# A change to a kernel

A Trainium2 kernel in raw Bass. Each change is traced through the code before it is run; then its result is given, and at the end why.

## The inputs

The reference program's inputs, by name, type and shape:

~~~text
x: float32 [1, 256, 1024]
ctx_4096: float32 [1, 4096, 1024]
L0_xattn_Wq: float32 [1024, 4096]
L0_xattn_Wk: float32 [1024, 512]
L0_xattn_Wv: float32 [1024, 512]
L0_xattn_Wo: float32 [4096, 1024]
L0_attn_qkv_w: float32 [12288, 1024]
L0_attn_out_w: float32 [1024, 4096]
L0_attn_gate_w: float32 [4096, 1024]
L0_attn_norm_w: float32 [4096]
L0_ffn_A: float32 [4, 16, 1024]
L0_ffn_B: float32 [4, 1024, 16]
L0_ffn_Wr: float32 [4, 1024]
~~~

## The kernel

This version passes the check below. Parts that the changes do not touch are left out, as marked.

~~~python
from contextlib import ExitStack
import numpy as np
import concourse.bass as bass
from concourse import mybir
F32 = mybir.dt.float32
F32R = mybir.dt.float32r
ALU = mybir.AluOpType
ACT = mybir.ActivationFunctionType
AX = mybir.AxisListType
# ... lines 10 to 15 stand in the diff
KV = CTX + TOK
KVT = KV // P
HEADS = 32
D = 128
KVH = 4
GROUP = HEADS // KVH
SCALE = 1.0 / float(np.sqrt(D))
EPS = 1e-5
BANK = 512
# ... lines 25 to 27 left out
PAIRS = HEADS // 2
# ... lines 29 to 34 left out
class Alloc:
# ... lines 36 to 39 left out
    def ps(self, name, shape, dt=F32):
        return self.ctx.enter_context(self.nc.psum_tensor(self.prefix + name, shape, dt))
    def sem(self, name):
        return self.ctx.enter_context(self.nc.semaphore(self.prefix + name))
def f32(ap):
    return ap.bitcast(F32)
def carve(region, col, *shape):
    names = "abcd"[:len(shape)]
    return region[:, col:col + int(np.prod(shape))].rearrange(
        f"p ({' '.join(names)}) -> p {' '.join(names)}", **dict(zip(names, shape)))
# ... lines 50 to 60 left out
def piece_columns(i):
    return slice(2 * P * ENDS[i - 1] if i else 0, 2 * P * ENDS[i])
# ... lines 63 to 66 left out
def keep_clock(pe, out, w, m, count):
    for _ in range(count):
        pe.matmul(out, w, m, start=True, stop=True)
class LayerNorm:
    def __init__(self, a, x_sb, h, turned, hT_hi, hT_lo, ident):
        self.x_sb, self.h, self.turned = x_sb, h, turned
        self.hT_hi, self.hT_lo, self.ident = hT_hi, hT_lo, ident
        self.stats = a.sb("ln_stats", [P, QT, 2, 6])
        self.mv = a.sb("ln_mv", [P, QT, 2])
        self.ve = a.sb("ln_ve", [P, QT])
# ... lines 77 to 80 left out
        self.small = [a.sem(f"ln_small{t}") for t in range(QT)]
        self.root_ready = a.sem("ln_root_ready")
        self.h_ready = a.sem("ln_h_ready")
        self.turned_ready = a.sem("ln_turned_ready")
        self.hi_ready = a.sem("ln_hi_ready")
        self.lo_ready = a.sem("ln_lo_ready")
    def dve_stats(self, dve, t, half):
        dve.bn_stats(self.stats[:, t, half, :], self.x_sb[:, t, half * 512:(half + 1) * 512]).then_inc(self.small[t], 1)
    def dve_variance(self, dve, t):
        one = slice(t, t + 1)
# ... lines 91 to 93 left out
        dve.tensor_scalar(self.ve[:, one], self.mv[:, t, 1:2], EPS, None, ALU.add).then_inc(self.small[t], 1)
    def dve_rows(self, dve, t):
        one = slice(t, t + 1)
        dve.wait_ge(self.root_ready, t + 1)
        dve.reciprocal(self.r0[:, one], self.root[:, one]).then_inc(self.small[t], 1)
        dve.wait_ge(self.small[t], 5)
        dve.tensor_tensor(self.t0[:, one], self.r0[:, one], self.r0[:, one], ALU.mult).then_inc(self.small[t], 1)
        dve.wait_ge(self.small[t], 6)
        dve.tensor_tensor(self.t0[:, one], self.t0[:, one], self.ve[:, one], ALU.mult).then_inc(self.small[t], 1)
        dve.wait_ge(self.small[t], 7)
        dve.tensor_scalar(self.t0[:, one], self.t0[:, one], -0.5, 1.5, ALU.mult, ALU.add).then_inc(self.small[t], 1)
        dve.wait_ge(self.small[t], 8)
        dve.tensor_tensor(self.rstd[:, one], self.r0[:, one], self.t0[:, one], ALU.mult).then_inc(self.small[t], 1)
        dve.wait_ge(self.small[t], 9)
        dve.tensor_scalar(self.h[:, t, :], self.x_sb[:, t, :], self.mv[:, t, 0:1], self.rstd[:, one],
                          ALU.subtract, ALU.mult).then_inc(self.h_ready, 1)
    def act_root(self, act, t):
        act.wait_ge(self.small[t], 4)
        act.activation(self.root[:, t:t + 1], self.ve[:, t:t + 1], ACT.Sqrt).then_inc(self.root_ready, 1)
# ... lines 113 to 131 stand in the diff
        w_raw = a.sb("w_raw", [P, KT, KVH * D])
        wk_hi = a.sb("wk_hi", [P, KT, KVH * D], F32R)
        wk_lo = a.sb("wk_lo", [P, KT, KVH * D], F32R)
        wv_hi = a.sb("wv_hi", [P, KT, KVH * D], F32R)
        wv_lo = a.sb("wv_lo", [P, KT, KVH * D], F32R)
        c_raw = carve(shared.f, 0, KT, CCHUNK)
        c_hi = [carve(shared.r[0], 0, KT, CCHUNK), a.sb("c_hi1", [P, KT, CCHUNK], F32R)]
        c_lo = [carve(shared.r[1], 0, KT, CCHUNK), a.sb("c_lo1", [P, KT, CCHUNK], F32R)]
        k_hi = a.sb("k_hi", [P, 2, CCHUNK], F32R)
        k_lo = a.sb("k_lo", [P, 2, CCHUNK], F32R)
        v_out = carve(shared.stage, 0, KVH, CCHUNK // P, D)
# ... lines 143 to 149 stand in the diff
        w_lo_ready = a.sem("w_lo_ready")
        c0_hi_ready = a.sem("c0_hi_ready")
        c0_lo_ready = a.sem("c0_lo_ready")
        c_in = a.sem("c_in")
        c_hi_ready = a.sem("c_hi_ready")
        c_lo_ready = a.sem("c_lo_ready")
# ... lines 156 to 170 left out
        def split_query(sp, m, load=True):
            if m is not None:
                sp.wait_ge(wq_hi_ready, m)
                sp.dma_start(wq_drams[0][bass.ds(m - 1, 1)].rearrange("h p k d -> p (h k) d"), f32(hT_hi[:, :, :])).then_inc(wq_stored, 16)
                sp.wait_ge(wq_lo_ready, m)
                sp.dma_start(wq_drams[1][bass.ds(m - 1, 1)].rearrange("h p k d -> p (h k) d"), f32(hT_lo[:, :, :])).then_inc(wq_stored, 16)
# ... lines 177 to 194 left out
        def _(sp):
# ... lines 196 to 221 left out
            for region, dram in zip(shared.first_weight, wq_drams):
# ... lines 223 to 225 left out
            for i in range(FIRST):
                for region, dram in zip(shared.r, k_drams):
# ... lines 228 to 230 left out
        def copy_keys(act, c, n):
            for g in range(KVH):
                act.wait_ge(k_ready, KVH * c + g + 1)
                act.wait_ge(k_stored[g % 2], 64 * c + 32 * (g // 2) + 32)
                act.activation(k_hi[:, g % 2, 0:n], k_ps[:, g, 0:n], ACT.Copy).then_inc(k_hi_ready, 1)
        def next_hi(act, c, par):
            act.wait_ge(c_in, 16 * (c + 1))
            act.wait_ge(v_ready, VT * c)
            act.activation(c_hi[par][:, :, :], c_raw[:, :, :], ACT.Copy).then_inc(c_hi_ready, 1)
        @block.scalar
        def _(act):
            for k in range(KT):
                act.wait_ge(tile_in[k], 32)
                act.activation(wk_hi[:, k, :], w_raw[:, k, :], ACT.Copy).then_inc(w_hi_ready, 1)
                act.activation(c_hi[0][:, k, :], c_raw[:, k, :], ACT.Copy).then_inc(c0_hi_ready, 1)
            for k in range(KT):
                act.wait_ge(tile_in[k], 48)
                act.activation(wv_hi[:, k, :], w_raw[:, k, :], ACT.Copy).then_inc(w_hi_ready, 1)
            act.wait_ge(c_in, 16)
            act.activation(c_hi[1][:, :, :], c_raw[:, :, :], ACT.Copy).then_inc(c_hi_ready, 1)
            copy_keys(act, 0, CCHUNK)
            for t in range(QT):
                ln.act_root(act, t)
            with act.Fori(0, NCHUNK // 2 - 1) as i:
                for par in range(2):
                    c = 2 * i + 1 + par
                    next_hi(act, c, par)
# ... lines 258 to 264 stand in the diff
            for m in range(PAIRS):
                pool.wait_ge(wq_in, 16 * m + 16)
                pool.wait_ge(wq_stored, 32 * m + 32)
                pool.tensor_copy(hT_hi[:, :, :], wq_raw).then_inc(wq_hi_ready, 1)
                pool.wait_ge(wq_hi_ready, m + 1)
                pool.tensor_tensor(hT_lo[:, :, :], wq_raw, f32(hT_hi[:, :, :]), ALU.subtract).then_inc(wq_lo_ready, 1)
        def copy_values(dve, c, tiles, t0=0):
# ... lines 272 to 275 left out
        def copy_low_keys(dve, c, n):
            for g in range(KVH):
                dve.wait_ge(k_hi_ready, KVH * c + g + 1)
                dve.tensor_tensor(k_lo[:, g % 2, 0:n], k_ps[:, g, 0:n], f32(k_hi[:, g % 2, 0:n]),
                                  ALU.subtract).then_inc(k_copied, 1)
        def split_low(dve, c, par):
            dve.wait_ge(c_hi_ready, c)
            dve.tensor_tensor(c_lo[par][:, :, :], c_raw[:, :, :], f32(c_hi[par][:, :, :]),
                              ALU.subtract).then_inc(c_lo_ready, 1)
        @block.vector
        def _(dve):
            dve.sem_inc(v_copied, VT)
            dve.sem_inc(k_copied, KVH)
            for k in range(KT):
                dve.wait_ge(w_hi_ready, k + 1)
                dve.tensor_tensor(wk_lo[:, k, :], w_raw[:, k, :], f32(wk_hi[:, k, :]), ALU.subtract).then_inc(w_lo_ready, 1)
                dve.wait_ge(c0_hi_ready, k + 1)
                dve.tensor_tensor(c_lo[0][:, k, :], c_raw[:, k, :], f32(c_hi[0][:, k, :]), ALU.subtract).then_inc(c0_lo_ready, 1)
            for k in range(KT):
                dve.wait_ge(w_hi_ready, KT + k + 1)
                dve.tensor_tensor(wv_lo[:, k, :], w_raw[:, k, :], f32(wv_hi[:, k, :]), ALU.subtract).then_inc(w_lo_ready, 1)
# ... lines 297 to 300 left out
            for t in range(QT):
                for half in range(2):
                    ln.dve_stats(dve, t, half)
                ln.dve_variance(dve, t)
                ln.dve_rows(dve, t)
            copy_values(dve, 0, VT)
            with dve.Fori(0, NCHUNK // 2 - 1) as i:
                for par in range(2):
                    c = 2 * i + 1 + par
                    split_low(dve, c + 1, par)
                    copy_low_keys(dve, c, CCHUNK)
# ... lines 312 to 318 stand in the diff
        def keys(pe, c, hi, lo, n):
            for g in range(KVH):
                pe.wait_ge(k_copied, KVH * c + g + 1)
                for k in range(KT):
                    w = slice(g * D, (g + 1) * D)
                    last = three_pass(pe, k_ps[:, g, 0:n], wk_hi[:, k, w], wk_lo[:, k, w],
                                      hi[:, k, 0:n], lo[:, k, 0:n], k == 0, k == KT - 1)
                last.then_inc(k_ready, 1)
        def values(pe, c, hi, lo, tiles, t0=0):
            for t in range(t0, tiles):
                pe.wait_ge(v_copied, VT * c + t + 1)
                for k in range(KT):
                    s = slice(t * P, (t + 1) * P)
# ... lines 332 to 335 left out
        def _(pe):
            keep_clock(pe, v_ps[:, 0, 0:P], ones[:, :], ident[:, :], 12)
            for k in range(KT):
                pe.wait_ge(c0_lo_ready, k + 1)
                pe.wait_ge(w_lo_ready, k + 1)
                for g in range(KVH):
                    w = slice(g * D, (g + 1) * D)
                    last = three_pass(pe, k_ps[:, g, :], wk_hi[:, k, w], wk_lo[:, k, w],
# ... lines 344 to 352 left out
                    keys(pe, c, c_hi[1 - par], c_lo[1 - par], CCHUNK)
                    values(pe, c, c_hi[1 - par], c_lo[1 - par], VT)
            pe.wait_ge(c_lo_ready, NCHUNK - 1)
            keys(pe, NCHUNK - 1, c_hi[1], c_lo[1], CCHUNK)
            values(pe, NCHUNK - 1, c_hi[1], c_lo[1], 1)
            pe.wait_ge(k_copied, KVH * (NCHUNK + 1))
# ... lines 359 to 365 stand in the diff
KEEP = 3
def piece_of(j):
    return next(i for i, end in enumerate(ENDS) if j < end)
def starts_piece(j):
    return j == 0 or j in ENDS
def cross_attention(nc, wq_drams, k_drams, v_dram, hT_hi, hT_lo, ident, ones, oT_dram, shared, proj, last_pair):
    with ExitStack() as ctx:
# ... lines 373 to 389 left out
        s_ps = a.ps("s_ps", [P, 4, BANK])
        o_ps = a.ps("o_ps", [P, W])
        r_ps = a.ps("r_ps", [P, W])
        t_ps = a.ps("t_ps", [P, W])
        q_ps = a.ps("q_ps", [P, 2, TOK])
# ... lines 395 to 417 left out
        o_stored = proj.stored
# ... lines 419 to 429 left out
        def load_weight(sp, m, first=False):
            if not first:
                sp.wait_ge(q_done, m)
            for tile, dram in zip((w_hi, w_lo), wq_drams):
                sp.dma_start(f32(tile[:, :, :]), dram[bass.ds(m, 1)].rearrange("h p k d -> p (h k) d")).then_inc(w_in, 16)
        def load_keys(sp, g, i):
            at = piece_columns(i)
            for region, dram in zip(shared.r, k_drams):
# ... lines 438 to 444 left out
        def sync_slot(sp, n, u, g, first=False, last=False):
# ... lines 446 to 448 left out
            if not has_next:
# ... lines 450 to 453 left out
                for step in range(2):
                    proj.load(sp, step, step)
# ... lines 456 to 479 left out
        def act_query(act, m, par):
            act.wait_ge(q_done, m + 1)
            act.activation(qT_hi[:, par, :], q_ps[:, :, :].rearrange("p h n -> p (h n)"), ACT.Copy).then_inc(q_hi_ready, 1)
        def act_row(act, n, b, j, first=False):
# ... lines 484 to 486 left out
            act.activation(rows[j], s_ps[:, 2 * b:2 * b + 2, :], ACT.Copy).then_inc(row_ready, 1)
# ... lines 488 to 503 left out
        def act_output(act, n, first):
# ... lines 505 to 507 left out
            act.activation(o_raw[:, :], o_ps[:, :], ACT.Copy).then_inc(o_copied, 1)
        def act_slot(act, n, u, g, first=False, last=False):
            has_prev, has_next, has_query = flags(u, first, last)
            for j in range(J):
# ... lines 512 to 519 left out
                if not has_next and j == 9:
                    proj.high(act, 0, 0)
# ... lines 522 to 525 left out
        def _(act):
# ... lines 527 to 535 left out
            act.activation(o_out, o_ps[:, :], ACT.Copy).then_inc(o_copied, 1)
            act.wait_ge(sum_spread, PAIRS)
            act.activation(last_pair.sums, t_ps[:, :], ACT.Copy).then_inc(last_pair.copied, 1)
        def pool_add(pool, n, j, first=False):
            pool.wait_ge(exp_done, J * n + j + 1)
            if j == 1:
                if not first:
                    pool.wait_ge(sum_ready, n)
                pool.tensor_tensor(sums[:, :, :], probs[0], probs[1], ALU.add).then_inc(added, 1)
            else:
                pool.wait_ge(added, (J - 1) * n + j - 1)
                pool.tensor_tensor(sums[:, :, :], sums[:, :, :], probs[j % KEEP], ALU.add).then_inc(added, 1)
        def pool_sum(pool, n, first):
# ... lines 549 to 551 left out
            pool.tensor_tensor(sum_row[:, :], sums[:, 0, :], sums[:, 1, :], ALU.add).then_inc(sum_ready, 1)
        def pool_output(pool, n, par, count):
            pool.wait_ge(o_copied, n + 1)
            pool.wait_ge(inverse_ready, 4 * n + 8)
            pool.wait_ge(o_stored[1 - par], count)
            pool.tensor_tensor(o_out, o_raw[:, :], inverse[:, :], ALU.mult).then_inc(o_ready, 1)
        def pool_slot(pool, n, u, g, first=False, last=False):
            has_prev, has_next, has_query = flags(u, first, last)
            for j in range(1, J):
                if has_next:
                    pool_add(pool, n, j, not has_prev)
                elif j % 2:
                    pool.wait_ge(exp_done, J * n + j + 1)
                    if j == 1:
                        pool.wait_ge(sum_ready, n)
                        pool.tensor_tensor(sums[:, :, :], probs[0], probs[1], ALU.add).then_inc(added, 1)
                    else:
                        pool.wait_ge(added, (J - 1) * n + j // 2)
                        pool.tensor_tensor(sums[:, :, :], sums[:, :, :], probs[j % KEEP], ALU.add).then_inc(added, 1)
# ... lines 571 to 578 left out
        def dve_query(dve, m, par):
            dve.wait_ge(q_hi_ready, m + 1)
            dve.tensor_tensor(qT_lo[:, par, :], q_ps[:, :, :].rearrange("p h n -> p (h n)"), f32(qT_hi[:, par, :]),
                              ALU.subtract).then_inc(q_lo_ready, 1)
# ... lines 583 to 606 left out
        def dve_shift(dve, n, j):
            dve.wait_ge(row_ready, J * n + j + 1)
            dve.wait_ge(spread, n + 1)
            dve.tensor_tensor(rows[j], rows[j], r_ps[:, :].unsqueeze(1).to_broadcast([P, 2, W]), ALU.subtract).then_inc(shifted, 1)
        def dve_inverse(dve, n, c):
            at = slice(c * P, (c + 1) * P)
# ... lines 613 to 616 left out
        def dve_add_last(dve, n, j):
# ... lines 618 to 620 left out
            else:
                dve.wait_ge(added_last, j // 2 - 1)
                dve.tensor_tensor(peak[:, :, :], peak[:, :, :], probs[j % KEEP], ALU.add).then_inc(added_last, 1)
        def dve_slot(dve, n, u, g, first=False, last=False):
            has_prev, has_next, has_query = flags(u, first, last)
            for j in range(J):
# ... lines 627 to 638 left out
                if not has_next and j == 11:
                    proj.low(dve, 0, 0)
# ... lines 641 to 654 left out
        def pe_query(pe, m, i0, i1, first_weight=None):
# ... lines 656 to 661 left out
            for i in range(i0, i1):
                h, k = i // KT, i % KT
                at = slice(h * D, (h + 1) * D)
                last = three_pass(pe, q_ps[:, h, :], hi[:, k, at], lo[:, k, at], hT_hi[:, k, :], hT_lo[:, k, :],
# ... lines 666 to 668 left out
        def pe_scores(pe, n, par, b, j, keys, first=False):
# ... lines 670 to 675 left out
            for t in range(2):
                at = slice((2 * j + t) * P, (2 * j + t + 1) * P)
# ... lines 678 to 680 left out
        def pe_peak(pe, n, first=False):
# ... lines 682 to 684 left out
            for b in range(W // P):
                at = slice(b * P, (b + 1) * P)
                last = pe.transpose(t_ps[:, at], peak[:, 0, at], ident[:, :])
            last.then_inc(peak_turned, 1)
        def pe_spread(pe, n, first=False):
# ... lines 690 to 692 left out
            for b in range(W // P):
                last = pe.matmul(r_ps[:, b * P:(b + 1) * P], max_q[:, b:b + 1].to_broadcast([P, P]), ident[:, :],
                                 start=True, stop=True)
            last.then_inc(spread, 1)
        def pe_values(pe, n, j, values, first):
# ... lines 698 to 702 left out
            for t in range(2):
                at = slice((2 * j + t) * P, (2 * j + t + 1) * P)
# ... lines 705 to 707 left out
        def pe_sums(pe, n):
            pe.wait_ge(sum_ready, n + 1)
            pe.wait_ge(max_ready, n + 2)
            pe.matmul(t_ps[:, :], ones[:, :], sum_row[:, :], start=True, stop=True).then_inc(sum_spread, 1)
        def pe_sums_last(pe):
# ... lines 713 to 715 left out
            pieces = [part[:, t, :] for part in (sums, peak) for t in range(2)]
            for i, part in enumerate(pieces):
                last = pe.matmul(t_ps[:, :], ones[:, :], part, start=i == 0, stop=i == len(pieces) - 1)
# ... lines 719 to 747 left out
            pe_query(pe, 2, 0, FILL)
            pe_spread(pe, 0, True)
            pe_query(pe, 2, FILL, 2 * KT)
            slots(pe, pe_slot)
            pe_sums_last(pe)
HP = 2
# ... lines 754 to 759 stand in the diff
        self.w_raw = [raw[:, i] for i in range(2)]
        self.s_raw = [s_raw[:, i] for i in range(2)]
        self.w_hi, self.w_lo, self.s_hi, self.s_lo = [[tile] for tile in even]
        self.step_in = [a.sem(f"step_in{i}") for i in range(2)]
        self.stored = [a.sem(f"stored{i}") for i in range(2)]
        self.hi_ready = a.sem("hi_ready")
        self.lo_ready = a.sem("lo_ready")
    def set_odd(self, odd):
        for tiles, tile in zip((self.w_hi, self.w_lo, self.s_hi, self.s_lo), odd):
            tiles.append(tile)
    def load(self, sp, s, par):
        sp.dma_start(self.w_raw[par], self.w[bass.ds(HP * s, HP)].rearrange("h p n -> p h n")).then_inc(self.step_in[par], 16)
        sp.dma_start(self.s_raw[par], self.srcT_dram[bass.ds(HP * s, HP)].rearrange("h p n -> p h n")).then_inc(self.step_in[par], 16)
    def high(self, act, s, par):
        act.wait_ge(self.step_in[par], 16 * (s - par) + 32)
        act.activation(self.s_hi[par], self.s_raw[par], ACT.Copy).then_inc(self.hi_ready, 1)
        for h in range(HP):
            act.activation(self.w_hi[par][:, h, :], self.w_raw[par][:, h, :], ACT.Copy).then_inc(self.hi_ready, 1)
    def low(self, eng, s, par):
        eng.wait_ge(self.hi_ready, SPLITS * s + 1)
        eng.tensor_tensor(self.s_lo[par], self.s_raw[par], f32(self.s_hi[par]), ALU.subtract).then_inc(self.lo_ready, 1)
        for h in range(HP):
            eng.wait_ge(self.hi_ready, SPLITS * s + 2 + h)
            eng.tensor_tensor(self.w_lo[par][:, h, :], self.w_raw[par][:, h, :], f32(self.w_hi[par][:, h, :]),
                              ALU.subtract).then_inc(self.lo_ready, 1)
def project_out(nc, name, proj, x_sb, h, hT_hi, hT_lo, ident, stores, prefetch, prefetches,
                norm=None, meanwhile=None, quarters=None, last_pair=None):
# ... lines 787 to 793 stand in the diff
        root = a.sb("root", [P, QT])
        t0 = a.sb("t0", [P, QT])
        r0 = a.sb("r0", [P, QT])
        summed = a.sem("summed")
        small = a.sem("small")
        root_ready = a.sem("root_ready")
        mm_done = a.sem("mm_done")
# ... lines 801 to 803 left out
        def load(sp, s, par):
            sp.wait_ge(proj.lo_ready, SPLITS * (s - 1))
            proj.load(sp, s, par)
        @block.sync
        def _(sp):
# ... lines 809 to 814 left out
            with sp.Fori(1 + prefetches, STEPS // 2 - 1) as i:
                for par in range(2):
                    load(sp, 2 * i + par, par)
            for sem, count in zip(proj.stored, stores):
                if count:
                    sp.wait_ge(sem, 16 * (count + 1))
            for par in range(2):
                load(sp, STEPS - 2 + par, par)
# ... lines 823 to 827 left out
        def _(act):
            proj.high(act, 1, 1)
            if norm is not None:
                act.wait_ge(small, 1)
                act.activation(root[:, :], ve[:, :], ACT.Sqrt).then_inc(root_ready, 1)
            def split(i, par):
                act.wait_ge(mm_done, 2 * i + par - 1)
                proj.high(act, 2 * i + par, par)
            if quarters is None:
                with act.Fori(1, STEPS // 2) as i:
                    for par in range(2):
                        split(i, par)
            else:
                for s in range(2, STEPS):
                    split(s // 2, s % 2)
                    if FIRST_QUARTER <= s < FIRST_QUARTER + 8:
# ... lines 844 to 856 stand in the diff
                dve.tensor_tensor(t0[:, :], r0[:, :], r0[:, :], ALU.mult).then_inc(small, 1)
                dve.wait_ge(small, 3)
                dve.tensor_tensor(t0[:, :], t0[:, :], ve[:, :], ALU.mult).then_inc(small, 1)
                dve.wait_ge(small, 4)
                dve.tensor_scalar(t0[:, :], t0[:, :], -0.5, 1.5, ALU.mult, ALU.add).then_inc(small, 1)
                dve.wait_ge(small, 5)
                dve.tensor_tensor(row_scale[:, :], r0[:, :], t0[:, :], ALU.mult).then_inc(small, 1)
            if quarters is None:
                with dve.Fori(1, STEPS // 2) as i:
                    for par in range(2):
                        proj.low(dve, 2 * i + par, par)
            else:
                for s in range(2, STEPS):
                    proj.low(dve, s, s % 2)
# ... lines 871 to 878 left out
            for t in range(QT):
                for half in range(2):
                    n = 2 * t + half
                    dve.wait_ge(y_ready, n + 1)
                    x = x_sb[:, t, half * BANK:(half + 1) * BANK]
                    if norm is None:
                        dve.tensor_tensor(x, y_ps[:, t, half, :], x, ALU.add).then_inc(x_ready, 1)
                    else:
                        dve.scalar_tensor_tensor(out=x, in0=y_ps[:, t, half, :], scalar=row_scale[:, t:t + 1],
# ... lines 888 to 898 stand in the diff
                              proj.w_hi[par][:, h, col], proj.w_lo[par][:, h, col], first, last)
        def step(pe, s, par, first=False):
            pe.wait_ge(proj.lo_ready, SPLITS * (s + 1))
            for h in range(HP):
                for t in range(QT):
                    for b in range(2):
                        last = part(pe, par, h, t, b, first and h == 0, False)
            last.then_inc(mm_done, 1)
        @block.tensor
        def _(pe):
            if norm is not None:
# ... lines 910 to 916 stand in the diff
            step(pe, 1, 1)
# ... lines 918 to 932 stand in the diff
                keep_clock(pe, y_ps[:, 0, 0, :], proj.s_hi[1][:, 0, 0:P], proj.w_hi[1][:, 0, 0:BANK], 9)
class LastPair:
    def __init__(self, a, shared, oT_dram, stored):
        self.out, self.oT_dram, self.stored = shared.out, oT_dram, stored
        self.sums = shared.stage[:, 0:W]
        self.inverse = shared.stage[:, W:2 * W]
# ... lines 939 to 941 left out
    def dve_inverse(self, dve, c):
        at = slice(c * P, (c + 1) * P)
        dve.wait_ge(self.copied, 1)
        dve.reciprocal(self.inverse[:, at], self.sums[:, at]).then_inc(self.inverted, 1)
    def dve_output(self, dve):
        out = self.out[:, :, :].rearrange("p h n -> p (h n)")
        dve.wait_ge(self.inverted, W // P)
        dve.tensor_tensor(out, out, self.inverse, ALU.mult).then_inc(self.ready, 1)
    def store(self, sp):
        sp.wait_ge(self.ready, 1)
        sp.dma_start(self.oT_dram[HEADS - 2:HEADS].rearrange("h p n -> p h n"), self.out[:, :, :]).then_inc(self.stored, 16)
class PairWeights:
    def __init__(self, a, w_qk, w_gv):
# ... lines 955 to 959 left out
        self.hi_ready = [a.sem(f"hi_ready{i}") for i in range(2)]
        self.lo_ready = [a.sem(f"lo_ready{i}") for i in range(2)]
        self.quarter_hi = a.sem("quarter_hi")
        self.quarter_lo = a.sem("quarter_lo")
    def load(self, sp, part, p):
        sp.dma_start(self.raw[part][:, :, :], self.w[part][bass.ds(p, 1)].rearrange("h p k n -> p (h k) n")).then_inc(self.arrived[part], 16)
    def load_half(self, sp, part, half):
        at = slice(half * KT // 2, (half + 1) * KT // 2)
        sp.dma_start(self.raw[part][:, at, :], self.w[part][0, :, at, :]).then_inc(self.arrived[part], 16)
    def first_hi(self, act, i):
        part, at = i // 4, slice(i % 4 * KT // 4, (i % 4 + 1) * KT // 4)
        act.wait_ge(self.arrived[part], 32)
        act.activation(self.hi[part][:, at, :], self.raw[part][:, at, :],
                       ACT.Copy).then_inc(self.hi_ready[part] if i % 4 == 3 else self.quarter_hi, 1)
    def first_lo(self, dve, i):
        part, at = i // 4, slice(i % 4 * KT // 4, (i % 4 + 1) * KT // 4)
        if i % 4 == 3:
            dve.wait_ge(self.hi_ready[part], 1)
        else:
            dve.wait_ge(self.quarter_hi, 3 * part + i % 4 + 1)
        dve.tensor_tensor(self.lo[part][:, at, :], self.raw[part][:, at, :], f32(self.hi[part][:, at, :]),
                          ALU.subtract).then_inc(self.lo_ready[part] if i % 4 == 3 else self.quarter_lo, 1)
def linear_attention(nc, weights, decay, norm_w, hT_hi, hT_lo, zT_dram, square_sum, proj, shared):
    with ExitStack() as ctx:
        a = Alloc(nc, ctx, "la_")
        w_hi, w_lo, raw = weights.hi, weights.lo, weights.raw
        norm = a.sb("norm", [P, HEADS])
# ... lines 987 to 1001 left out
        qk_ps = a.ps("qk_ps", [P, 2, 2, TOK])
        g_ps = a.ps("g_ps", [P, 2, TOK])
        v_ps = a.ps("v_ps", [P, QT, 2 * D])
        a_ps = a.ps("a_ps", [P, 2, QT, TOK])
        o_ps = a.ps("o_ps", [P, 2, TOK])
        norm_in = a.sem("norm_in")
        w_in, w_hi_ready, w_lo_ready = weights.arrived, weights.hi_ready, weights.lo_ready
# ... lines 1009 to 1029 left out
        z_stored = proj.stored[0]
        zeroed = a.sem("zeroed")
        block = ctx.enter_context(nc.Block())
        parts = ((0, slice(0, TOK)), (1, slice(P, TOK)))
# ... lines 1034 to 1039 left out
        def _(sp):
# ... lines 1041 to 1043 left out
            for part in range(2):
                sp.wait_ge(w_lo_ready[part], 1)
                weights.load(sp, part, 1)
# ... lines 1047 to 1056 left out
            sp.wait_ge(qk_ready, HEADS)
            sp.wait_ge(z_stored, 16 * (PAIRS - 1))
            for step in range(2):
                proj.load(sp, step, step)
# ... lines 1061 to 1063 left out
        def _(pool):
            pool.memset(square_sum[:, :, :], 0.0).then_inc(sq_added, 1)
# ... lines 1066 to 1068 left out
            def add_squares(p):
                pool.wait_ge(sq_ready, p + 2)
                pool.wait_ge(sq_added, p + 1)
                pool.tensor_tensor(square_sum[:, :, :], square_sum[:, :, :], squares[:, :, :], ALU.add).then_inc(sq_added, 1)
            with pool.Fori(0, PAIRS - 1) as p:
                add_squares(p)
            proj.low(pool, 0, 0)
            add_squares(PAIRS - 1)
        def act_split(act, part, p):
            act.wait_ge(w_in[part], 16 * (p + 2))
            act.activation(w_hi[part][:, :, :], raw[part][:, :, :], ACT.Copy).then_inc(w_hi_ready[part], 1)
        def act_qk(act, p):
# ... lines 1081 to 1083 left out
            for h in range(2):
                act.wait_ge(qk_done, 2 * p + h + 1)
                act.activation(qk_hi[:, h, :, :], qk[:, h, :, :], ACT.Copy).then_inc(qk_hi_ready, 1)
        def act_v(act, p):
# ... lines 1088 to 1090 left out
            act.activation(v_hi[:, :, :], v[:, :, :], ACT.Copy).then_inc(v_hi_ready, 1)
# ... lines 1092 to 1095 left out
        def act_decayed(act, p):
            for h in range(2):
                act.wait_ge(m_ready, 4 * p + 2 * h + 2)
                for jt, at in parts:
                    act.activation(m_hi[:, h, jt, at], m[:, h, jt, at], ACT.Copy).then_inc(m_hi_ready, 1)
# ... lines 1101 to 1104 left out
        def act_pair(act, p, prefetch):
# ... lines 1106 to 1113 left out
            else:
                proj.high(act, 0, 0)
# ... lines 1116 to 1130 left out
        def dve_split(dve, part, p):
            dve.wait_ge(w_hi_ready[part], p + 1)
            dve.tensor_tensor(w_lo[part][:, :, :], raw[part][:, :, :], f32(w_hi[part][:, :, :]),
                              ALU.subtract).then_inc(w_lo_ready[part], 1)
        def dve_qk(dve, p):
            for h in range(2):
                dve.wait_ge(qk_sig, 2 * p + h + 1)
                dve.tensor_tensor(qk[:, h, :, :], qk_ps[:, h, :, :], sig_qk[:, h, :, :], ALU.mult).then_inc(qk_done, 1)
            for h in range(2):
                dve.wait_ge(qk_hi_ready, 2 * p + h + 1)
                dve.tensor_tensor(qk_lo[:, h, :, :], qk[:, h, :, :], f32(qk_hi[:, h, :, :]), ALU.subtract).then_inc(qk_lo_ready, 1)
        def dve_v(dve, p):
            dve.wait_ge(v_sig, p + 1)
            dve.tensor_tensor(v[:, :, :], v_ps[:, :, :], sig_v[:, :, :], ALU.mult).then_inc(v_done, 1)
            dve.wait_ge(v_hi_ready, p + 1)
            dve.tensor_tensor(v_lo[:, :, :], v[:, :, :], f32(v_hi[:, :, :]), ALU.subtract).then_inc(v_lo_ready, 1)
        def dve_decayed(dve, p):
            dve.wait_ge(dec_in, 16 * (p + 1))
            for h in range(2):
                dve.wait_ge(a_ready, 2 * p + h + 1)
                for jt, at in parts:
                    dve.tensor_tensor(m[:, h, jt, at], a_ps[:, h, jt, at], dec[:, h, 0:TOK - jt * P], ALU.mult).then_inc(m_ready, 1)
            for h in range(2):
                dve.wait_ge(m_hi_ready, 4 * p + 2 * h + 2)
                for jt, at in parts:
                    dve.tensor_tensor(m_lo[:, h, jt, at], m[:, h, jt, at], f32(m_hi[:, h, jt, at]), ALU.subtract).then_inc(m_lo_ready, 1)
        def dve_z(dve, p):
# ... lines 1158 to 1160 left out
            for h in range(2):
                dve.scalar_tensor_tensor(out=z[:, h, :], in0=gate[:, h, :], scalar=norm[:, bass.ds(2 * p + h, 1)],
                                         in1=o_ps[:, h, :], op0=ALU.mult, op1=ALU.mult).then_inc(z_ready, 1)
# ... lines 1164 to 1184 left out
        def pe_features(pe, out, part, col):
            for k in range(KT):
                c = slice(col * D, (col + 1) * D)
                last = three_pass(pe, out, w_hi[part][:, k, c], w_lo[part][:, k, c], hT_hi[:, k, :], hT_lo[:, k, :],
                                  k == 0, k == KT - 1)
            return last
        def pe_qk(pe, p, wait=True):
            pe.wait_ge(w_lo_ready[0], p + 1)
            for h in range(2):
                if wait:
                    pe.wait_ge(qk_done, 2 * p + h - 1)
                for part in range(2):
                    last = pe_features(pe, qk_ps[:, h, part, :], 0, 2 * h + part)
                last.then_inc(qk_ready, 1)
        def pe_v(pe, p, wait=True):
# ... lines 1200 to 1202 left out
            for t in range(QT):
                for k in range(KT):
                    tok = slice(t * P, (t + 1) * P)
                    last = three_pass(pe, v_ps[:, t, :], hT_hi[:, k, tok], hT_lo[:, k, tok], w_hi[1][:, k, 2 * D:4 * D],
                                      w_lo[1][:, k, 2 * D:4 * D], k == 0, k == KT - 1)
            last.then_inc(v_ready, 1)
        def pe_gate(pe, p, wait=True):
# ... lines 1210 to 1214 left out
        def pe_scores(pe, p):
            for h in range(2):
                pe.wait_ge(qk_lo_ready, 2 * p + h + 1)
                for jt in range(QT):
                    key = slice(jt * P, (jt + 1) * P)
# ... lines 1220 to 1222 left out
        def pe_values(pe, p):
# ... lines 1224 to 1227 left out
            for h in range(2):
                pe.wait_ge(m_lo_ready, 4 * p + 2 * h + 2)
                for jt in range(QT):
                    f = slice(h * D, (h + 1) * D)
# ... lines 1232 to 1253 left out
def lora_mixture(nc, wra_hi, wra_lo, wb_hi, wb_lo, hT_hi, hT_lo, ident, ones, x_sb, out):
    LORA_SCALE = 16.0 / float(np.sqrt(16.0))
    with ExitStack() as ctx:
# ... lines 1257 to 1261 left out
        earlier = a.sb("earlier", [P, QT, EXPERTS, EXPERTS])
# ... lines 1263 to 1273 left out
        lm_ps = a.ps("lm_ps", [P, QT, EXPERTS])
        ahlT_ps = a.ps("ahlT_ps", [ER + EXPERTS, BANK])
        grT_ps = a.ps("grT_ps", [ER, BANK])
        y_ps = a.ps("y_ps", [P, QT, 2, BANK])
        lm_ready = a.sem("lm_ready")
        lm_copied = a.sem("lm_copied")
        small = a.sem("small")
# ... lines 1281 to 1284 left out
        turned = a.sem("turned")
# ... lines 1286 to 1297 left out
        def _(pe):
            for k in range(KT):
                last = three_pass(pe, ahlT_ps[:, 0:TOK], wra_hi[:, k, :], wra_lo[:, k, :], hT_hi[:, k, :],
                                  hT_lo[:, k, :], k == 0, k == KT - 1)
            last.then_inc(ah_ready, 1)
            pe.wait_ge(ah_copied, 1)
            logits = slice(ER, ER + EXPERTS)
            for t in range(QT):
                last = pe.transpose(lm_ps[:, t, :], ahlT[logits, t * P:(t + 1) * P], ident[logits, logits])
            last.then_inc(lm_ready, 1)
            keep_clock(pe, ahlT_ps[:, :], wra_hi[:, 0, :], hT_hi[:, 0:2, :], 10)
            pe.wait_ge(gr_ready, QT)
            for t in range(QT):
                last = pe.transpose(grT_ps[:, t * P:(t + 1) * P], gr[:, t, :], ident[:, :])
            last.then_inc(turned, 1)
            pe.wait_ge(gmT_ready, 3)
            for t in range(QT):
                for b in range(2):
                    tok, col = slice(t * P, (t + 1) * P), slice(b * BANK, (b + 1) * BANK)
                    three_pass(pe, y_ps[:, t, b, :], gmT_hi[:, tok], gmT_lo[:, tok], wb_hi[:, col], wb_lo[:, col],
                               True, True).then_inc(y_ready, 1)
        @block.scalar
        def _(act):
# ... lines 1321 to 1323 left out
            act.activation(ahlT[:, :], ahlT_ps[:, 0:TOK], ACT.Copy).then_inc(ah_copied, 1)
# ... lines 1325 to 1329 left out
        def _(dve):
            for i in range(EXPERTS):
                for value, to in ((1.0, slice(0, i)), (0.0, slice(i, EXPERTS))):
# ... lines 1333 to 1345 left out
            dve.tensor_tensor(level[:, :, :, :], level[:, :, :, :], earlier[:, :, :, :], ALU.mult).then_inc(small, 1)
            dve.wait_ge(small, 4)
            dve.tensor_tensor(below[:, :, :, :], below[:, :, :, :], level[:, :, :, :], ALU.add).then_inc(small, 1)
            dve.wait_ge(small, 5)
            dve.tensor_reduce(rank[:, :, :], below[:, :, :, :], AX.X, ALU.add).then_inc(small, 1)
            dve.wait_ge(small, 6)
            dve.wait_ge(exp_ready, 1 + QT)
            dve.scalar_tensor_tensor(out=ec[:, :, :], in0=rank[:, :, :], scalar=2.0, in1=e[:, :, :], op0=ALU.is_lt,
                                     op1=ALU.mult).then_inc(small, 1)
            dve.wait_ge(small, 7)
            dve.tensor_reduce(total[:, :], ec[:, :, :], AX.X, ALU.add).then_inc(small, 1)
# ... lines 1357 to 1359 left out
            dve.scalar_tensor_tensor(out=gates[:, :, :], in0=ec[:, :, :], scalar=LORA_SCALE,
                                     in1=inverse[:, :].unsqueeze(2).to_broadcast([P, QT, EXPERTS]), op0=ALU.mult,
                                     op1=ALU.mult).then_inc(small, 1)
# ... lines 1363 to 1367 left out
            dve.wait_ge(turned, 1)
            dve.tensor_tensor(gmT[:, :], grT_ps[:, 0:TOK], ahlT[0:ER, :], ALU.mult).then_inc(gmT_ready, 1)
# ... lines 1370 to 1372 left out
            dve.tensor_tensor(gmT_lo[:, :], gmT[:, :], f32(gmT_hi[:, :]), ALU.subtract).then_inc(gmT_ready, 1)
            for t in range(QT):
                for b in range(2):
                    dve.wait_ge(y_ready, 2 * t + b + 1)
                    x = x_sb[:, t, b * BANK:(b + 1) * BANK]
                    dve.tensor_tensor(x, y_ps[:, t, b, :], x, ALU.add).then_inc(res_ready, 1)
def perceiver_layer(nc, x, ctxT, wk, wv, wq, wo, w_qk, w_gv, decay, norm_w, w_out, w_ra, w_b, out):
    k_drams = [nc.dram_tensor(f"kT_{part}_scratch", (KVH, D, KV), F32, kind="Internal").ap() for part in ("hi", "lo")]
    wq_drams = [nc.dram_tensor(f"wq_{part}_scratch", (PAIRS, P, KT, 2 * D), F32, kind="Internal").ap() for part in ("hi", "lo")]
    v_dram = nc.dram_tensor("v_scratch", (KVH, P, KVT, D), F32, kind="Internal").ap()
    oT_dram = nc.dram_tensor("oT_scratch", (HEADS, D, TOK), F32, kind="Internal").ap()
    zT_dram = nc.dram_tensor("zT_scratch", (HEADS, D, TOK), F32, kind="Internal").ap()
    with ExitStack() as ctx:
        a = Alloc(nc, ctx, "")
        ident = a.sb("ident", [P, P])
        ones = a.sb("ones", [P, P])
        x_sb = a.sb("x_sb", [P, QT, HIDDEN])
        shared = Shared(a)
        s_raw = carve(shared.stage, 0, 2, HP, TOK)
        zero_done = a.sem("zero_done")
        with nc.Block() as block:
            @block.gpsimd
            def _(pool):
                pool.memset(ones[:, :], 1.0)
                pool.memset(ident[:, :], 0.0).then_inc(zero_done, 1)
                pool.wait_ge(zero_done, 1)
                pool.affine_select(out=ident[:, :], in_=ident[:, :], compare_op=ALU.not_equal, fill=1.0, base=0,
                                   pattern=[[-1, P]], channel_multiplier=1)
        r0, r1 = shared.r
        wo_proj = Projection(Alloc(nc, ctx, "wo_p_"), oT_dram, wo, carve(shared.f, 0, 2, HP, HIDDEN),
                             carve(f32(r0[:, :]), 2 * HP * TOK, 2, HP, TOK),
                             (carve(r1, 0, HP, HIDDEN), carve(r1, HP * HIDDEN, HP, HIDDEN),
                              carve(r0, 0, HP, TOK), carve(r0, HP * TOK, HP, TOK)))
        last_pair = LastPair(a, shared, oT_dram, wo_proj.stored[(PAIRS - 1) % 2])
        with ExitStack() as inner:
            b = Alloc(nc, inner, "x_")
            hT_hi = b.sb("hT_hi", [P, KT, TOK], F32R)
            hT_lo = b.sb("hT_lo", [P, KT, TOK], F32R)
            project_keys_values(nc, x, ctxT, wk, wv, wq, x_sb, hT_hi, hT_lo, ident, ones, k_drams, v_dram, wq_drams, shared)
            cross_attention(nc, wq_drams, k_drams, v_dram, hT_hi, hT_lo, ident, ones, oT_dram, shared, wo_proj, last_pair)
        square_sum = a.sb("square_sum", [P, 2, TOK])
        weights = PairWeights(Alloc(nc, ctx, "pair_"), w_qk, w_gv)
        hT_hi = a.sb("hT_hi", [P, KT, TOK], F32R)
        hT_lo = a.sb("hT_lo", [P, KT, TOK], F32R)
        def load_first_pair(sp, i):
            weights.load_half(sp, i // 2, i % 2)
        with ExitStack() as inner:
            b = Alloc(nc, inner, "wo_")
            wo_proj.set_odd([b.sb(f"odd{i}", [P, HP, n], F32R)[:, :, :] for i, n in enumerate((HIDDEN, HIDDEN, TOK, TOK))])
            project_out(nc, "wo_", wo_proj, x_sb, carve(shared.f, 0, QT, HIDDEN), hT_hi, hT_lo, ident,
                        (PAIRS // 2, PAIRS // 2), load_first_pair, 4, quarters=weights, last_pair=last_pair)
        raw, hi = [tile[0][:, :, :].rearrange("p k n -> p (k n)") for tile in (weights.raw, weights.hi)]
        out_proj = Projection(Alloc(nc, ctx, "lo_p_"), zT_dram, w_out, carve(raw, 0, 2, HP, HIDDEN), s_raw,
                              (carve(hi, 0, HP, HIDDEN), carve(hi, HP * HIDDEN, HP, HIDDEN),
                               carve(r1, 8 * D, HP, TOK), carve(r1, 8 * D + HP * TOK, HP, TOK)))
        linear_attention(nc, weights, decay, norm_w, hT_hi, hT_lo, zT_dram, square_sum, out_proj, shared)
        out_proj.set_odd((carve(r0, 0, HP, HIDDEN), carve(r0, HP * HIDDEN, HP, HIDDEN),
                          carve(r1, 8 * D + 2 * HP * TOK, HP, TOK), carve(r1, 8 * D + 3 * HP * TOK, HP, TOK)))
# ... lines 1431 to 1441 left out
        def split_mixture(pool):
# ... lines 1443 to 1446 left out
            pool.tensor_tensor(wb_lo[:, :], wb[:, :], f32(wb_hi[:, :]), ALU.subtract)
            pool.tensor_tensor(wra_lo[:, :, :], wra[:, :, :], f32(wra_hi[:, :, :]), ALU.subtract)
        project_out(nc, "lo_", out_proj, x_sb, carve(shared.f, 0, QT, HIDDEN), hT_hi, hT_lo, ident,
                    (PAIRS, 0), load_mixture, 1, norm=(square_sum, ones), meanwhile=split_mixture)
        lora_mixture(nc, wra_hi, wra_lo, wb_hi, wb_lo, hT_hi, hT_lo, ident, ones, x_sb, out)
def decay_table():
    layer, layers = 1, 32
    factor = 1.0 - layer / (layers - 1 + 1e-05) + 1e-05
    slope = (2.0 ** (-8.0 / HEADS)) ** (np.arange(HEADS) + 1.0) * factor
# ... lines 1456 to 1458 left out
def kernel(x, ctx_4096, L0_xattn_Wq, L0_xattn_Wk, L0_xattn_Wv, L0_xattn_Wo, L0_attn_qkv_w, L0_attn_out_w,
# ... lines 1460 to 1462 left out
    def turned(w):
        return np.asarray(w).T.reshape(KT, P, -1).transpose(1, 0, 2)
    qkv = turned(L0_attn_qkv_w).reshape(P, KT, PAIRS, 2, 3, D)
    gate = turned(L0_attn_gate_w).reshape(P, KT, PAIRS, 2, D)
    w_gv = np.stack([gate, qkv[:, :, :, :, 2]], axis=3)
    data = {
# ... lines 1469 to 1473 left out
        "wo": np.asarray(L0_xattn_Wo).reshape(HEADS, D, HIDDEN),
# ... lines 1475 to 1492 left out
~~~

## The check

Each version is built for the chip and then run in the instruction-level simulator with its race detector on. The run must end, and the outputs must be finite and agree with the reference within bounds. A version can fail by a data race, a semaphore race, a deadlock, NaN or inf, wrong values, a read of memory that it has not written, or a refusal by the build. The simulator fills memory that was never written with NaN and refuses most reads of bytes that still belong to an earlier tile. The race detector takes semaphore waits and drains, with what follows from them, as order. Queue order serves between TensorE's matmuls and transposes, except in the row-tile case below; on another engine it does not order a compute instruction's write after an earlier compute instruction's read, whatever the distance. It also counts as data races, when nothing orders them, two engines on one PSUM bank and 32-partition quadrant, reads included; two matmuls from different row tiles of one tiling mode into one bank and quadrant; and two Pool instructions in which different Q7 cores both read or both write the same 16 partitions, the cores being counted from each operand's start partition. A wait on an engine's compute instruction covers its earlier compute instructions. Most reads of SBUF or PSUM bytes last written under another tensor's name are refused, padding included.

## Change 1, to the kernel above

~~~diff
--- before.py
+++ after.py
@@ -10,6 +10,7 @@
 P = 128
 HIDDEN = 1024
 KT = HIDDEN // P
+HALF = KT // 2
 TOK = 256
 QT = TOK // P
 CTX = 4096
@@ -113,19 +114,22 @@
     def pe_turn(self, pe, t):
         pe.wait_ge(self.h_ready, t + 1)
         for k in range(KT):
-            last = pe.transpose(self.turned[:, k, t * P:(t + 1) * P], self.h[:, t, k * P:(k + 1) * P], self.ident[:, :])
-            if t == QT - 1 and k % 2:
+            last = pe.transpose(self.turned[:, t, k, :], self.h[:, t, k * P:(k + 1) * P], self.ident[:, :])
+            if k % HALF == HALF - 1:
                 last.then_inc(self.turned_ready, 1)
-    def act_hi(self, act):
-        for b in range(KT // 2):
-            act.wait_ge(self.turned_ready, b + 1)
-            act.activation(self.hT_hi[:, 2 * b:2 * b + 2, :], self.turned[:, 2 * b:2 * b + 2, :],
-                           ACT.Copy).then_inc(self.hi_ready, 1)
-    def dve_lo(self, dve):
-        for b in range(KT // 2):
-            dve.wait_ge(self.hi_ready, b + 1)
-            dve.tensor_tensor(self.hT_lo[:, 2 * b:2 * b + 2, :], self.turned[:, 2 * b:2 * b + 2, :],
-                              f32(self.hT_hi[:, 2 * b:2 * b + 2, :]), ALU.subtract).then_inc(self.lo_ready, 1)
+    def piece(self, t, b):
+        return slice(b * HALF, (b + 1) * HALF), slice(t * P, (t + 1) * P)
+    def act_hi(self, act, t):
+        for b in range(2):
+            k, tok = self.piece(t, b)
+            act.wait_ge(self.turned_ready, 2 * t + b + 1)
+            act.activation(self.hT_hi[:, k, tok], self.turned[:, t, k, :], ACT.Copy).then_inc(self.hi_ready, 1)
+    def dve_lo(self, dve, t):
+        for b in range(2):
+            k, tok = self.piece(t, b)
+            dve.wait_ge(self.hi_ready, 2 * t + b + 1)
+            dve.tensor_tensor(self.hT_lo[:, k, tok], self.turned[:, t, k, :], f32(self.hT_hi[:, k, tok]),
+                              ALU.subtract).then_inc(self.lo_ready, 1)
 def project_keys_values(nc, x, ctxT, wk, wv, wq, x_sb, hT_hi, hT_lo, ident, ones, k_drams, v_dram, wq_drams, shared):
     with ExitStack() as ctx:
         a = Alloc(nc, ctx, "kv_")
@@ -143,7 +147,7 @@
         k_ps = a.ps("k_ps", [P, KVH, BANK])
         v_ps = a.ps("v_ps", [P, CCHUNK // P, BANK])
         ln = LayerNorm(a, x_sb, w_raw[:, 0:2 * QT, :].rearrange("p (t a) b -> p t (a b)", a=2),
-                       k_ps[:, :, :].rearrange("p g (a n) -> p (g a) n", n=TOK), hT_hi, hT_lo, ident)
+                       k_ps[:, :, :].rearrange("p (t h) (a n) -> p t (h a) n", t=QT, n=P), hT_hi, hT_lo, ident)
         x_in = a.sem("x_in")
         tile_in = [a.sem(f"tile_in{k}") for k in range(KT)]
         w_hi_ready = a.sem("w_hi_ready")
@@ -258,7 +262,8 @@
                     copy_keys(act, c, CCHUNK)
             copy_keys(act, NCHUNK - 1, CCHUNK)
             act.wait_ge(wq_stored, 32 * (PAIRS + 1))
-            ln.act_hi(act)
+            for t in range(QT):
+                ln.act_hi(act, t)
             copy_keys(act, NCHUNK, TOK)
         @block.gpsimd
         def _(pool):
@@ -312,7 +317,8 @@
                     copy_values(dve, c, VT)
             copy_low_keys(dve, NCHUNK - 1, CCHUNK)
             copy_values(dve, NCHUNK - 1, 1)
-            ln.dve_lo(dve)
+            for t in range(QT):
+                ln.dve_lo(dve, t)
             copy_values(dve, NCHUNK - 1, VT, 1)
             copy_low_keys(dve, NCHUNK, TOK)
             copy_values(dve, NCHUNK, QT)
@@ -359,7 +365,7 @@
             for t in range(QT):
                 ln.pe_turn(pe, t)
             values(pe, NCHUNK - 1, c_hi[1], c_lo[1], VT, 1)
-            pe.wait_ge(ln.lo_ready, KT // 2)
+            pe.wait_ge(ln.lo_ready, 2 * QT)
             keys(pe, NCHUNK, hT_hi, hT_lo, TOK)
             values(pe, NCHUNK, hT_hi, hT_lo, QT)
 FILL = 8
@@ -754,6 +760,7 @@
 STEPS = HEADS // HP
 SPLITS = 1 + HP
 FIRST_QUARTER = 6
+LAST_PARTS = ((0, 0, 0), (0, 0, 1), (0, 1, 0), (1, 0, 0), (1, 0, 1), (0, 1, 1), (1, 1, 0), (1, 1, 1))
 class Projection:
     def __init__(self, a, srcT_dram, w, raw, s_raw, even):
         self.srcT_dram, self.w = srcT_dram, w
@@ -787,7 +794,7 @@
     with ExitStack() as ctx:
         a = Alloc(nc, ctx, name)
         y_ps = a.ps("y_ps", [P, QT, 2, BANK])
-        turned = a.ps("turned", [P, KT, TOK])
+        turned = a.ps("turned", [P, QT, KT, P])
         ln = LayerNorm(a, x_sb, h, turned, hT_hi, hT_lo, ident)
         row_scale = a.sb("row_scale", [P, QT])
         ve = a.sb("ve", [P, QT])
@@ -844,13 +851,13 @@
                         quarters.first_hi(act, s - FIRST_QUARTER)
             for t in range(QT):
                 ln.act_root(act, t)
-            ln.act_hi(act)
+                ln.act_hi(act, t)
         @block.vector
         def _(dve):
             proj.low(dve, 1, 1)
             if norm is not None:
                 dve.wait_ge(summed, 1)
-                dve.tensor_scalar(ve[:, :], turned[:, 0, 0:QT], 1.0 / (HEADS * D), EPS, ALU.mult, ALU.add).then_inc(small, 1)
+                dve.tensor_scalar(ve[:, :], turned[:, 0, 0, 0:QT], 1.0 / (HEADS * D), EPS, ALU.mult, ALU.add).then_inc(small, 1)
                 dve.wait_ge(root_ready, 1)
                 dve.reciprocal(r0[:, :], root[:, :]).then_inc(small, 1)
                 dve.wait_ge(small, 2)
@@ -888,11 +895,10 @@
                                                  in1=x, op0=ALU.mult, op1=ALU.add).then_inc(x_ready, 1)
                     dve.wait_ge(x_ready, n + 1)
                     ln.dve_stats(dve, t, half)
-                    if t > 0 and half == 0:
-                        ln.dve_rows(dve, t - 1)
                 ln.dve_variance(dve, t)
-            ln.dve_rows(dve, QT - 1)
-            ln.dve_lo(dve)
+                ln.dve_rows(dve, t)
+            for t in range(QT):
+                ln.dve_lo(dve, t)
         def part(pe, par, h, t, b, first, last):
             tok, col = slice(t * P, (t + 1) * P), slice(b * BANK, (b + 1) * BANK)
             return three_pass(pe, y_ps[:, t, b, :], proj.s_hi[par][:, h, tok], proj.s_lo[par][:, h, tok],
@@ -910,7 +916,7 @@
                 square_sum, ones = norm
                 for t in range(QT):
                     for h in range(2):
-                        last = pe.matmul(turned[:, 0, t:t + 1], square_sum[:, h, t * P:(t + 1) * P], ones[:, 0:1],
+                        last = pe.matmul(turned[:, 0, 0, t:t + 1], square_sum[:, h, t * P:(t + 1) * P], ones[:, 0:1],
                                          start=h == 0, stop=h == 1)
                 last.then_inc(summed, 1)
             step(pe, 0, 0, True)
@@ -918,15 +924,16 @@
             with pe.Fori(1, STEPS // 2 - 1) as i:
                 step(pe, 2 * i, 0)
                 step(pe, 2 * i + 1, 1)
-            step(pe, STEPS - 2, 0)
-            pe.wait_ge(proj.lo_ready, SPLITS * STEPS)
-            for t in range(QT):
-                for b in range(2):
-                    for h in range(HP):
-                        last = part(pe, 1, h, t, b, False, h == HP - 1)
+            pe.wait_ge(proj.lo_ready, SPLITS * (STEPS - 1))
+            for par, t, b in LAST_PARTS:
+                if (par, t, b) == (1, 0, 0):
+                    pe.wait_ge(proj.lo_ready, SPLITS * STEPS)
+                for h in range(HP):
+                    last = part(pe, par, h, t, b, False, par == 1 and h == HP - 1)
+                if par == 1:
                     last.then_inc(y_ready, 1)
             pe.wait_ge(x_ready, 1)
-            for t, count in zip(range(QT), (8, 10)):
+            for t, count in zip(range(QT), (1, 13)):
                 keep_clock(pe, y_ps[:, 0, 0, :], proj.s_hi[1][:, 0, 0:P], proj.w_hi[1][:, 0, 0:BANK], count)
                 ln.pe_turn(pe, t)
             if norm is None:
~~~

### Trace

1. The diff, hunk by hunk.
 - Adds `HALF = KT // 2` = 4.
 - `pe_turn`, `act_hi` and `dve_lo` index `turned` as [t, k, token]. `turned_ready`, `hi_ready` and `lo_ready` advance per (t, half), and hT slices become `[:, k, tok]`.
 - The key/value stage views `k_ps` as `p t (h a) n`.
 - ACT and DVE there loop over t. PE waits `ln.lo_ready` for `2 * QT`.
 - Adds `LAST_PARTS`.
 - `project_out` declares `turned` as `[P, QT, KT, P]`, and ACT alternates `act_root(t)` and `act_hi(t)`.
 - The norm's sum uses `turned[:, 0, 0, t:t+1]`.
 - DVE runs `dve_rows(t)` right after `dve_variance(t)`, then `dve_lo` for both t.
 - PE replaces `step(pe, STEPS - 2, 0)` and the last step with a mixed order, and the clock-keeping counts change to (1, 13).

2. Layout in `project_out`. One t holds 8 × 128 × 4 = 4096 bytes, two banks. `y_ps` takes four banks and `turned` takes four, 16 KiB as before. Piece (t, b) is k = 4b..4b+3, 4 × 128 × 4 = 2048 bytes, exactly one bank: `turned` bank 2t + b. In the key/value stage, KVH = 4 splits as t = 2, h = 2, and 512 as a = 4, n = 128. Index k = 4h + a has stride 128 throughout, since 4 × 128 = 512, so (h a) merges to 8 = KT and bank 2t + k // 4. Both views agree.

3. Counts. `if k % HALF == HALF - 1` fires at k = 3 and k = 7 for each t: values 1, 2 (t = 0) and 3, 4 (t = 1). ACT waits for `2 * t + b + 1` = 1, 2, 3, 4, in the order PE produces them, and DVE waits for the same values on `hi_ready`. The end value of `lo_ready` is 4; the key/value stage waits for `2 * QT` = 4, where `KT // 2` was also 4. These close.

4. Could PE write a bank that ACT or DVE reads? The Trainium skill's PSUM page makes two engines on one bank and quadrant an error, reads included. PE finishes bank 2t + b before its increment, and later transposes go to other banks. ACT's read of a bank ends with `hi_ready`, and only then does DVE read it. While DVE is on bank 4 ACT may be on bank 6. Clock-keeping writes `y_ps[:, 0, 0, :]`, bank 0, behind `pe.wait_ge(x_ready, 1)`, which DVE raises when its only read of that bank has completed. No pair meets.

5. Key/value stage re-use. `pe.wait_ge(k_copied, KVH * (NCHUNK + 1))` precedes the transposes into `k_ps`, and `keys(pe, NCHUNK, ...)` rewrites those banks only after `lo_ready` 4, hence after all ACT and DVE reads. hT_hi and hT_lo were Pool's staging for the stored queries. ACT still waits `wq_stored, 32 * (PAIRS + 1)` before its first write, and DVE follows ACT through `hi_ready`. Covered.

6. New operands. `self.hT_hi[:, k, tok]` is [128, 4, 128] with steps 256 and 1; `self.turned[:, t, k, :]` is [128, 4, 128]; `f32(...)` on a sliced tile occurs already in `f32(m_hi[:, h, jt, at])`. The four pieces tile all of [KT, TOK]: k halves 0–3 and 4–7, tokens 0–127 and 128–255. DVE takes one PSUM input, the other SBUF. Every byte of hT is written.

7. Does ACT's new order deadlock? ACT: `act_root(0)` needs `small[0]` at 4, from DVE's stats and variance of t = 0. DVE's `dve_rows(0)` needs `root_ready` 1, then raises `h_ready` to 1. PE reaches `pe_turn(0)` after all eight last parts and `x_ready` 1, needing nothing of ACT beyond `h_ready` 1. `act_hi(0)` then gets `turned_ready` 2. ACT goes on to `act_root(1)`, which needs `small[1]` at 4. DVE gets there by `y_ready` 3 and 4, both issued before the turns. DVE's `dve_rows(1)` waits for `root_ready` 2, which ACT gives after `act_hi(0)`; that depends on no DVE work past `h_ready` 1. `dve_lo` comes last. No cycle.

8. The accumulation order. Bank (t, b) receives its par 0 part before its par 1 part for all four: (0,0), (0,1), (1,0), and (0,1,1) before (1,1,1). Stop falls only on par 1, h = 1. Increments on `y_ready` come in order (0,0), (0,1), (1,0), (1,1), matching DVE's `n + 1` with n = 2t + half. The wait `SPLITS * (STEPS - 1)` = 45 equals what `step` for 14 waited for, `SPLITS * (s + 1)`. The wait for 48 stands before the first par 1 part. No flag clears another bank's bits.

9. The removed `step` also took away its `mm_done` increment. Do the printed waits still finish? Remaining increments: steps 0, 1 and 2i, 2i + 1 for i = 1..6, so 14. `act.wait_ge(mm_done, 2 * i + par - 1)` is largest at i = 7, par = 1: 14. That suffices. A reader of `mm_done` in left-out lines (871 to 878) cannot be excluded, though none is printed.

10. Earlier `dve_rows(0)`: its h lies in `shared.f`, which in the "wo_" case is `w_raw[0]`, columns 0 to 2047. The write now comes after `y_ready` 2 rather than 3. The last readers of `w_raw[0]` are ACT's `high` and DVE's `low` for step 14. PE waited for `lo_ready` 48 before raising `y_ready` 1, and `lo_ready` follows `hi_ready`, so both reads are finished. PE's outstanding (0,1,1) reads `r0` and `r1` tiles, not `shared.f`. In the "lo_" case raw is in `weights.raw`. The Newton chain waits on `small[t]` 5 to 9 unchanged.

11. Earlier `act_hi(0)` writes hT while PE keeps the clock with `s_hi[1]` and `w_hi[1]`. These are separate tiles in "wo_" and carved from `r1` and `r0` in "lo_"; hT is its own allocation. The clock-keeping reads and the hT writes share no bytes.

12. The norm sum: `turned[:, 0, 0, 0:2]` is in the first bank of `turned`, read by DVE after `summed`. PE rewrites that bank only after `h_ready` 1, which follows that DVE read through `small`, `row_scale` and `x_ready`. Ordered.

13. Forecast: the version should pass. The riskiest new access is ACT reading `turned` for t = 0 while PE transposes t = 1; it is closed by the layout, one bank per (t, half), with `turned_ready` raised at k = 3 and 7. The remaining doubt is an unprinted reader of `mm_done`.

Verdict before the run: it passes the check (chance of passing: 88 in 100).

### Result

The version passed the check. It also gave the right result on a Trainium2 chip.

## Why change 1 passed

A near version failed with a data race:

~~~text
PsumBankConflict: PSUM bank conflict (core 0): Activation READ(kv_k_ps) and the earlier PE WRITE(kv_k_ps) both use PSUM bank 0, partitions 0-31, and nothing orders them: the earlier instruction is PE instruction #1486 and engine Activation is only synchronized with PE instructions through #1480.
Prior Instruction I-1598 :  PE Matmult out=[dt.float32@kv_k_ps_set+384:[[2048, 128], [1, 128]]] in=[dt.float32@ident_set:[[128, 128], [1, 128]], dt.float32@kv_w_raw_set+1152:[[4096, 128], [1, 128]]] start_tensor_calc=True stop_tensor_calc=True is_transpose=True tile_size=(128, 128) tile_position=(0, 0) 
[cut]
~~~

From that version to this one (the hunks that bear on the fault; 2 others are left out):

~~~diff
--- before.py
+++ after.py
@@ -115,5 +115,5 @@
         pe.wait_ge(self.h_ready, t + 1)
         for k in range(KT):
-            last = pe.transpose(self.turned[:, k, t * P:(t + 1) * P], self.h[:, t, k * P:(k + 1) * P], self.ident[:, :])
+            last = pe.transpose(self.turned[:, t, k, :], self.h[:, t, k * P:(k + 1) * P], self.ident[:, :])
             if k % HALF == HALF - 1:
                 last.then_inc(self.turned_ready, 1)
@@ -124,10 +124,10 @@
             k, tok = self.piece(t, b)
             act.wait_ge(self.turned_ready, 2 * t + b + 1)
-            act.activation(self.hT_hi[:, k, tok], self.turned[:, k, tok], ACT.Copy).then_inc(self.hi_ready, 1)
+            act.activation(self.hT_hi[:, k, tok], self.turned[:, t, k, :], ACT.Copy).then_inc(self.hi_ready, 1)
     def dve_lo(self, dve, t):
         for b in range(2):
             k, tok = self.piece(t, b)
             dve.wait_ge(self.hi_ready, 2 * t + b + 1)
-            dve.tensor_tensor(self.hT_lo[:, k, tok], self.turned[:, k, tok], f32(self.hT_hi[:, k, tok]),
+            dve.tensor_tensor(self.hT_lo[:, k, tok], self.turned[:, t, k, :], f32(self.hT_hi[:, k, tok]),
                               ALU.subtract).then_inc(self.lo_ready, 1)
 def project_keys_values(nc, x, ctxT, wk, wv, wq, x_sb, hT_hi, hT_lo, ident, ones, k_drams, v_dram, wq_drams, shared):
@@ -148,5 +148,5 @@
         v_ps = a.ps("v_ps", [P, CCHUNK // P, BANK])
         ln = LayerNorm(a, x_sb, w_raw[:, 0:2 * QT, :].rearrange("p (t a) b -> p t (a b)", a=2),
-                       k_ps[:, :, :].rearrange("p g (a n) -> p (g a) n", n=TOK), hT_hi, hT_lo, ident)
+                       k_ps[:, :, :].rearrange("p (t h) (a n) -> p t (h a) n", t=QT, n=P), hT_hi, hT_lo, ident)
         x_in = a.sem("x_in")
         tile_in = [a.sem(f"tile_in{k}") for k in range(KT)]
@@ -795,5 +795,5 @@
         a = Alloc(nc, ctx, name)
         y_ps = a.ps("y_ps", [P, QT, 2, BANK])
-        turned = a.ps("turned", [P, KT, TOK])
+        turned = a.ps("turned", [P, QT, KT, P])
         ln = LayerNorm(a, x_sb, h, turned, hT_hi, hT_lo, ident)
         row_scale = a.sb("row_scale", [P, QT])
~~~

The place most easily broken is the handover of `turned` in halves per t. `turned_ready` now rises after four transposes of one t, while PE goes straight on to further transposes. What keeps it right is the layout `a.ps("turned", [P, QT, KT, P])` and, over `k_ps`, `"p (t h) (a n) -> p t (h a) n"`: each piece (t, b) is 4 × 128 fp32 = 2048 bytes, one whole bank, so PE's later transposes lie in other banks than the piece ACT or DVE reads.

The near version has the same increments and waits but keeps `self.turned[:, k, t * P:(t + 1) * P]`. There a bank holds two k for all 256 tokens, so t = 0 and t = 1 share it. The message shows this: the PE transpose at `kv_k_ps_set+384` is k = 1, t = 1 (256 + 128), in bank 0, and ACT reads bank 0 while synchronized with PE only through #1480. The write, #1486, is six later; #1480 is then k = 3 of t = 0, the first increment.

The deciding rule, two engines on one PSUM bank and quadrant with nothing ordering them, is in the message and in the Trainium skill's PSUM page, which measures it as a hardware error on trn2. The failing version's chip run: not run.

The trace in hindsight. Steps 2 and 4 decided it: one bank per piece, and PE's later writes in other banks. Step 8's order claim holds, since each bank's par 0 entry in `LAST_PARTS` precedes its par 1 entry. Step 6's "f32(...) on a sliced tile occurs already" is right about `m_hi`. Recounted: 45, 48, 14 increments of `mm_done`, `lo_ready` 4. Steps 9 and 13 left open a reader of `mm_done` in left-out lines; the pass settles that nothing there hangs in the simulator, and the chip run gave the right result. Step 12's chain rests partly on unprinted lines.

To carry over. When a PSUM handover is split into smaller pieces, map each piece to its bank and check that the producer's next writes, before the consumer finishes, fall in other banks; the semaphore counts alone do not show it.
